# A change to a kernel

A Trainium2 kernel in raw Bass. Each change is traced through the code before it is run; then its result is given, and at the end why.

## The inputs

The reference program's inputs, by name, type and shape:

~~~text
L0_attn_x: float32 [2, 2048, 256]
L0_attn_ln_g: float32 [256]
L0_attn_ln_b: float32 [256]
L0_attn_W_in: float32 [256, 1024]
L0_attn_conv_w: float32 [512, 1, 4]
L0_attn_conv_b: float32 [512]
L0_attn_W_b: float32 [512, 16]
L0_attn_W_c: float32 [512, 16]
L0_attn_W_delta: float32 [512, 512]
L0_attn_b_delta: float32 [512]
L0_attn_log_A: float32 [512, 16]
L0_attn_Dp: float32 [512]
L0_attn_W_out: float32 [512, 256]
L0_ffn_rW1: float32 [256, 512]
L0_ffn_rb1: float32 [512]
L0_ffn_rW2: float32 [512, 4]
L0_ffn_rb2: float32 [4]
L0_ffn_We1: float32 [4, 256, 1024]
L0_ffn_be1: float32 [4, 1024]
L0_ffn_We2: float32 [4, 1024, 256]
L0_ffn_be2: float32 [4, 256]
L1_attn_Wq: float32 [256, 256]
L1_attn_bq: float32 [256]
L1_attn_Wk: float32 [256, 256]
L1_attn_bk: float32 [256]
L1_attn_Wv: float32 [256, 256]
L1_attn_bv: float32 [256]
L1_attn_Wo: float32 [256, 256]
L1_attn_bo: float32 [256]
L1_attn_Wqs: float32 [3, 16]
L1_attn_bqs: float32 [3]
L1_attn_Wks: float32 [3, 16]
L1_attn_bks: float32 [3]
L1_attn_Wvs: float32 [3, 16]
L1_attn_bvs: float32 [3]
L1_attn_temp: float32 []
L1_ffn_W1: float32 [256, 1024]
L1_ffn_b1: float32 [1024]
L1_ffn_W2: float32 [1024, 256]
L1_ffn_b2: float32 [256]
~~~

## The kernel

This version passes the check below. Parts that the changes do not touch are left out, as marked.

~~~python
from contextlib import ExitStack
import numpy as np
import concourse.bass as bass
from concourse import mybir
F32 = mybir.dt.float32
BF16 = mybir.dt.bfloat16
I32 = mybir.dt.int32
ALU = mybir.AluOpType
ACT = mybir.ActivationFunctionType
AX = mybir.AxisListType
P = 128
B, L, D = 2, 2048, 256
TOK = B * L
CH = 512
NCH = TOK // CH
CB = L // CH
# ... lines 17 to 19 left out
DB = DI // P
NS = 16
# ... lines 22 to 25 left out
NH = 16
HD = D // NH
# ... lines 28 to 36 left out
def at_least(engine, semaphore, value):
    if not (isinstance(value, int) and value <= 0):
        engine.wait_ge(semaphore, value)
def wait_alone(engine, passed, semaphore, value):
    at_least(engine, semaphore, value)
    engine.sem_inc(passed, 1)
def layer_norm(nc, dve, steps, c, src, dst, tmp, passed):
    done = [0]
    def step(last, alone=False):
# ... lines 46 to 51 left out
    stats, mv, ve, half, seed, r, t = tmp
    n = src.shape[1]
    for i in range(n):
        last = nc.vector.bn_stats(stats[:, i, :], src[:, i, :])
    step(last, alone=True)
    for i in range(n):
        last = nc.vector.bn_aggr(mv[:, i, :], stats[:, i, :])
# ... lines 59 to 63 left out
    for _ in range(3):
# ... lines 65 to 68 left out
        last = nc.vector.tensor_scalar(dst[:, i, :], src[:, i, :], mv[:, i, 0:1], r[:, i:i + 1],
                                       ALU.subtract, ALU.mult)
    step(last)
    assert done[0] == LN_STEPS
def norm_stats(nc, dve, steps, c, src, tmp, passed):
# ... lines 74 to 76 left out
        last = nc.vector.bn_stats(stats[:, i, :], src[:, i, :])
    last.then_inc(steps, 1)
    wait_alone(dve, passed, steps, c * NORM_STEPS + 1)
    for i in range(n):
        last = nc.vector.bn_aggr(mv[:, i, :], stats[:, i, :])
    last.then_inc(steps, 1)
def norm_apply(nc, done, src, dst, tmp):
    r, shift = tmp[5], tmp[6]
    for i in range(src.shape[1]):
        last = nc.scalar.activation(dst[:, i, :], src[:, i, :], ACT.Identity, scale=r[:, i:i + 1],
                                    bias=shift[:, i:i + 1])
    last.then_inc(done, 1)
def ln_buffers(sb, name):
    return (sb(name + "_stats", [P, TT, 6])[:], sb(name + "_mv", [P, TT, 2])[:],
# ... lines 91 to 109 stand in the diff
        w_bc3 = sb("w_bc3", [P, DB, 3 * 2 * NS])
        w_out = sb("w_out", [P, DB, D])
        cols = sb("cols", [P, a["cols"].shape[1]])
# ... lines 113 to 123 left out
        bqs = sb("bqs", [CX2, NH])
# ... lines 125 to 127 left out
            return cols[:, k:k + 1]
        xn_tok = sb("xn_tok", [P, TT, D])
# ... lines 130 to 145 stand in the diff
        sel = sb("sel", [6 * NS, 2 * NS], BF16)
        state = sb("state", [P, NS, DB])
# ... lines 148 to 175 left out
        ps = ctx.enter_context(nc.psum_tensor("ps1", [P, 8, CH], F32))
# ... lines 177 to 183 left out
        s = {n: sem(n) for n in names}
# ... lines 185 to 193 left out
        use = {key: i for i, key in enumerate(order)}
# ... lines 195 to 236 left out
        def _(sp):
# ... lines 238 to 266 left out
            def store_v(c):
                tok = bass.ds(c * CH, CH)
                for pair in range(2):
                    wait_read(sp, c, ("v_tok", pair))
                    sp.sem_inc(s["passed_sp"], 1)
                sp.dma_start(scr["v"][tok, :].rearrange("(s p) n -> p s n", p=P), v_tok)\
                    .then_inc(s["v_stored"], 16)
            def store_parts(c, i, name):
                wait_alone(sp, s["passed_sp"], s["parts_steps"], c * 8 + 4 * i + 4)
                for m in range(KD):
                    rows = bass.ds((c // CB) * D + m * P, P)
                    sp.dma_start(scr[name][rows, bass.ds(c % CB, 1), :, :].rearrange("p o i t -> p (o i) t"),
                                 parts[:, :, m, :]).then_inc(s[name + "_stored"], 16)
            def store_kb(c):
                wait_alone(sp, s["passed_sp"], s["kb_steps"], c * 5 + 5)
                sp.dma_start(scr["kb"][bass.ds((c // CB) * NH, NH), bass.ds(c % CB, 1), :, :]
                             .rearrange("p o i t -> p (o i) t"), kb_parts[:]).then_inc(s["kb_stored"], 16)
            def iteration(i):
                f, m, q = i + 1, i - 1, i - 2
                for n in range(NS):
# ... lines 287 to 295 left out
                        store_x2(q)
                    if n == 4 and inside(q):
# ... lines 298 to 303 stand in the diff
                        load_w1(m, 2 + (n - 8) // 2)
                    if n == 9 and inside(q):
# ... lines 306 to 315 left out
                        load_w2(i, 0)
                    if n == 15 and inside(f):
# ... lines 318 to 323 stand in the diff
            for t, name in mamba_loads[4:]:
                sp.dma_start(t[:], a[name]).then_inc(s["w_mamba"], 16)
            for t, name in moe_loads:
                sp.dma_start(t[:], a[name]).then_inc(s["w_moe"], 16)
            for t, src in moe_rows:
                sp.dma_start(t, src.partition_broadcast(P)).then_inc(s["w_moe"], 16)
# ... lines 330 to 333 left out
            for name, n in (("x2", 1), ("v", 1), ("q", 2), ("k", 2), ("kb", 1)):
                sp.wait_ge(s[name + "_stored"], 16 * n * chunks)
# ... lines 336 to 341 stand in the diff
                at_least(pe, s["bx_ready"], DB * (c * NS + n - 1))
                mm(ps[:, 2 + n % 2, :], sel[:, n:n + 1].to_broadcast([6 * NS, P]), bc3[:], start=True, stop=True)\
# ... lines 344 to 430 left out
            def base(c):
# ... lines 432 to 440 left out
            def up(c, e, half):
                pe.wait_ge(w1_loaded[e % 2], 16 * (c * 2 + e // 2 + 1))
                for i in range(4 * half, 4 * half + 4):
                    key = ("up", e, i)
                    wait_free(pe, c, key)
                    for k in range(KD):
# ... lines 447 to 452 stand in the diff
                wait_read(pe, c, ("up", e, HB - 2))
                wait_read(pe, c, ("up", e, HB - 1))
# ... lines 455 to 459 left out
                if DOWN_AFTER[at] is not None:
# ... lines 461 to 465 left out
                for i in range(2):
                    for k in range(HB):
# ... lines 468 to 474 stand in the diff
                    last = mm(bank(key)[0:rows], w[:, k, :], rhs[:, k, :],
                              start=k == 0, stop=k == KD - 1)
# ... lines 477 to 524 left out
            def key_bias(c, i):
# ... lines 526 to 529 left out
                mm(ps[0:NH, 4, :], bqs[:], cr, start=True, stop=True).then_inc(s["kb_mm"], 1)
            def iteration(i):
                f, m, q = i + 1, i - 1, i - 2
                if isinstance(i, int) and i == 1:
# ... lines 534 to 539 stand in the diff
                    if n == 1 and inside(m):
                        project_out(m)
# ... lines 542 to 590 left out
                    if n == 14 and inside(m):
                        base(m)
                    if inside(i) and n + 2 < NS:
                        broadcast(i, n + 2)
# ... lines 595 to 600 stand in the diff
        @block.scalar
        def _(act):
            fn = nc.scalar.activation
            def decays(c, n):
                for m in range(DB):
                    if n == 0 and m == 0:
                        act.wait_ge(s["delta_ready"], (c + 1) * 2)
                    at_least(act, s["h_ready"], (c * NS + n - 2) * DB + m + 1)
                    fn(decay[:, n % 2, m, :], delta[:, m, :], ACT.Exp,
                       scale=neg_a[:, n * DB + m:n * DB + m + 1]).then_inc(s["decay_ready"], 1)
            def y_begin(c):
                at_least(act, s["g_ready"], c)
                act.wait_ge(s["xb_ready"], (c + 1) * DB)
                for m in range(DB):
                    fn(y[:, m, :], xb[:, m, :], ACT.Copy, scale=col("d_skip", m)).then_inc(s["y_begun"], 1)
# ... lines 616 to 635 left out
            def silus(c):
                act.wait_ge(s["edge_added"], c + 1)
                for e in range(DB):
                    fn(xb[:, e, :], xb[:, e, :], ACT.Silu).then_inc(s["xb_ready"], 1)
# ... lines 640 to 644 left out
            def copy_delta(c, m):
# ... lines 646 to 650 left out
                src = ps[:, 5, :]
                fn(pre[:, m, :], src, ACT.Identity, bias=col("b_delta", m)).then_inc(s["pre_ready"], 1)
                fn(soft[:, m, :], src, ACT.Abs, bias=col("b_delta", m)).then_inc(s["abs_ready"], 1)
            def softplus(c):
                act.wait_ge(s["abs_ready"], (c + 1) * DB)
                for i in range(2):
                    half = slice(2 * i, 2 * i + 2)
                    fn(soft[:, half], soft[:, half], ACT.Exp, scale=-1.0).then_inc(s["soft_ready"], 1)
                for i in range(2):
                    half = slice(2 * i, 2 * i + 2)
# ... lines 661 to 791 left out
            iterations(act, iteration)
# ... lines 793 to 798 stand in the diff
            def conv(c, pair):
                for tap in range(TAPS - 1):
                    back = TAPS - 1 - tap
                    for j in range(2):
# ... lines 803 to 807 left out
                        v.scalar_tensor_tensor(xb[:, e, back:], ps[:, 4 + j, 0:CH - back], col("conv_w", tap * DB + e),
                                               xb[:, e, back:], ALU.mult, ALU.add).then_inc(s["conv_steps"], 1)
            def split_bc(c):
# ... lines 811 to 816 left out
                v.tensor_tensor(bc_rest, bc_f[:], bc3[:], ALU.subtract).then_inc(steps, 1)
# ... lines 818 to 821 left out
                v.tensor_tensor(bc3[4 * NS:, :], bc_rest[4 * NS:, :], bc_mid[4 * NS:, :],
                                ALU.subtract).then_inc(steps, 1)
            def deltas(c):
                at_least(dve, s["decay_ready"], c * NS * DB)
                for i in range(2):
                    half = slice(2 * i, 2 * i + 2)
# ... lines 828 to 833 left out
                for i in range(2):
                    half = slice(2 * i, 2 * i + 2)
# ... lines 836 to 844 left out
                v.tensor_tensor(ps[:, 0, :], du[:, m, :], ps[:, 2 + n % 2, :], ALU.mult).then_inc(s["bx_ready"], 1)
# ... lines 846 to 860 left out
                v.tensor_tensor(g[:], y[:], gate[:], ALU.mult).then_inc(s["g_ready"], 1)
# ... lines 862 to 903 left out
            def base(c):
                dve.wait_ge(s["down_read"], c * 2 * NE + 6)
                for j in (1, 0):
                    dve.wait_ge(s["base_mm"], 2 * c + 2 - j)
                    rows = x1_tok[:, 2 * j:2 * j + 2, :].rearrange("p s n -> p (s n)")
# ... lines 909 to 940 left out
            def split_bias(c):
                dve.wait_ge(s["kb_scaled"], c + 1)
                at_least(dve, s["kb_stored"], 16 * c)
                steps, at, part = s["kb_steps"], c * 5, [kb_parts[:, i, :] for i in range(3)]
# ... lines 945 to 951 left out
            def iteration(i):
                f, m, q = i + 1, i - 1, i - 2
                if isinstance(i, int) and i == 1:
                    dve.wait_ge(s["w_moe"], W_MOE)
                    v.tensor_scalar(wqs[CX_AT:, :], wqs[CX_AT:, :], -1.0, None, ALU.mult).then_inc(s["signs_set"], 1)
                    v.tensor_scalar(bqs[CX_AT:, :], bqs[CX_AT:, :], -1.0, None, ALU.mult).then_inc(s["signs_set"], 1)
                for n in range(NS):
# ... lines 959 to 989 left out
                    if n == 0 and inside(q):
                        down(q, NE - 1, 1)
# ... lines 992 to 997 stand in the diff
                        split_bias(q)
                    if n == 14 and inside(f):
# ... lines 1000 to 1005 stand in the diff
            v.memset(powers[:, 0], EPS).then_inc(s["powers_set"], 1)
# ... lines 1007 to 1012 left out
            v.tensor_scalar(neg_a[:], neg_a[:], -1.0, None, ALU.mult).then_inc(s["setup_dve"], 1)
# ... lines 1014 to 1017 left out
        def _(pool):
            def times_c(c, n):
                pool.wait_ge(c_loaded[n % C_RING], 16 * (c * (NS // C_RING) + n // C_RING + 1))
                pool.wait_ge(s["h_ready"], (c * NS + n + 1) * DB)
                pool.wait_ge(s["state_kept"], c * NS + n + 1)
                for m in range(DB):
                    last = nc.gpsimd.tensor_tensor(h[:, n % 2, m, :], h[:, n % 2, m, :],
                                                   c_sb[:, n % C_RING, :], ALU.mult)
                last.then_inc(s["hc_ready"], 1)
            def add_y(c, n):
# ... lines 1028 to 1030 left out
                else:
                    pool.wait_ge(s["y_added"], c * NS + n)
# ... lines 1033 to 1038 stand in the diff
                    pool.wait_ge(s["halo_set"], 1)
                else:
                    pool.wait_ge(s["tap_ready"], c * DB)
                for tap in range(TAPS - 1):
                    k = COL_AT["conv_w"] + tap * DB
                    nc.gpsimd.tensor_tensor(edge[:, tap, :, 0:TAPS - 1 - tap], halo[:, :, tap:],
                                            cols[:, k:k + DB].unsqueeze(2).to_broadcast([P, DB, TAPS - 1 - tap]),
                                            ALU.mult).then_inc(steps, 1)
# ... lines 1047 to 1061 left out
            def split(c, i, src, part):
                steps, at = s["parts_steps"], c * 8 + 4 * i
                if part == 0:
                    if i == 0:
                        wait_read(pool, c, ("q", 0))
                        wait_read(pool, c, ("q", 1))
                        wait_alone(pool, s["passed_pool"], s["k_stored"], 32 * c)
                    else:
                        pool.wait_ge(s["k_steps"], KD * c + KD)
                        wait_alone(pool, s["passed_pool"], s["q_stored"], 32 * c + 32)
                    nc.gpsimd.tensor_copy(parts[:, 0], src).then_inc(steps, 1)
                elif part == 1:
                    pool.wait_ge(steps, at + 1)
                    nc.gpsimd.tensor_tensor(src, src, parts[:, 0], ALU.subtract).then_inc(steps, 1)
                elif part == 2:
                    wait_alone(pool, s["passed_pool"], steps, at + 2)
                    nc.gpsimd.tensor_copy(parts[:, 1], src).then_inc(steps, 1)
                else:
                    pool.wait_ge(steps, at + 3)
                    nc.gpsimd.tensor_tensor(parts[:, 2], src, parts[:, 1], ALU.subtract).then_inc(steps, 1)
            def scale(name, c):
                stats, mv, ve, half, seed, r, shift = ln_tmp
# ... lines 1084 to 1086 left out
                nc.gpsimd.tensor_tensor(half, mv[:, :, 0], powers[:, 2], ALU.mult).then_inc(scaled, 1)
# ... lines 1088 to 1090 left out
                nc.gpsimd.tensor_tensor(shift, half, r, ALU.mult).then_inc(scaled, 1)
            def iteration(i):
                f, m, q = i + 1, i - 1, i - 2
                for n in range(NS):
# ... lines 1095 to 1103 left out
                        add_y(i, n)
                    if n == 1 and inside(f):
# ... lines 1106 to 1111 stand in the diff
                        split(q, 1, k_f[:], n - 9)
            pool.wait_ge(s["powers_set"], 3)
# ... lines 1114 to 1144 stand in the diff
    back = 1
    while S_BANK[(i - back) % PER_HEAD] != S_BANK[i]:
        back += 1
    return i - back
def turn_use(step, half):
    at = PAIR * step + half
    if step > FOLD_STEP:
        at += 1
    if step > TURN_STEP:
        at += 1
# ... lines 1155 to 1186 stand in the diff
        x3 = sb("x3", [P, TT, D])
        x3b = sb("x3b", [P, TT, D])
        x3T = sb("x3T", [P, KD, CH])
        hid = sb("hid_f", [P, HB, CH])
        ysum = sb("ysum", [P, TT, D])
# ... lines 1192 to 1246 stand in the diff
            def store_y(c):
                sp.wait_ge(s["ln4_steps"], (c + 1) * LN_STEPS)
                sp.dma_start(out[bass.ds(c * CH, CH), :].rearrange("(s p) n -> p s n", p=P), ysum[:])\
# ... lines 1250 to 1252 left out
            with sp.Fori(0, chunks // 2) as r:
                for j in range(2):
                    c = 2 * r + j
                    wait_alone(sp, s["passed_sp"], s["bias_added"], c + 1)
                    load_x2((c + 2) & (NCH - 1), j)
                    store_y(c)
            sp.wait_ge(s["y_stored"], 16 * chunks)
            for j in range(2):
                sp.wait_ge(x2_loaded[j], 16 * (chunks // 2 + 1))
            for j in range(ROT):
                sp.wait_ge(stack_loaded[j], (heads // ROT + (j < 3)) * STACK_DMAS)
            sp.wait_ge(neg_loaded[0], 16 * (heads // ROT + 1))
            sp.wait_ge(s["neg_stored"], 16 * (heads + 1))
        @block.tensor
        def _(pe):
            mm = nc.tensor.matmul
            def slot(n):
                return M_AT + PAIR * n
            def max_free(use):
                at_least(pe, s["max_read"], use - PAIR + 1)
            def max_pair(use, side, turn, j, t, half):
                if t == 0 and half == 0:
                    pe.wait_ge(stack_loaded[j], (turn + 1) * STACK_DMAS)
                max_free(use)
                for i in range(PAIR):
                    k = PAIR * half + i
                    last = mm(ps[:, slot(side) + i, :], qs[0:K_MAX, j, t * P:(t + 1) * P],
                              ks[0:K_MAX, j, k * CH:(k + 1) * CH], start=True, stop=True)
                last.then_inc(s["max_mm"], 1)
            def turn_max(use, side, u):
                pe.wait_ge(s["max_ready"], u + 1)
                max_free(use)
                nc.tensor.transpose(ps[0:KT, slot(side), 0:P], row_max[:], ident[:]).then_inc(s["max_mm"], 1)
            def scores(u, j, step, qc):
                i = step * STEP + qc
                at_least(pe, s["probs_ready"], u * PER_HEAD + earlier(i) + 1 + CREDIT)
                mm(ps[:, S_BANK[i], :], ks[0:K_ALL, j, step * P:(step + 1) * P],
                   qs[0:K_ALL, j, qc * CH:(qc + 1) * CH], start=True, stop=True).then_inc(s["scores_mm"], 1)
            def values(u, j, step):
                if step == 0:
                    pe.wait_ge(s["v_staged"], u + 1)
                    at_least(pe, s["av_copied"], u)
                pe.wait_ge(s["probs_ready"], u * PER_HEAD + (step + 1) * STEP + CREDIT)
# ... lines 1296 to 1298 left out
                last.then_inc(s["av_mm"], 1)
            def turn_values(use, side, u):
                pe.wait_ge(s["av_copied"], u + 1)
# ... lines 1302 to 1305 left out
                last.then_inc(s["max_mm"], 1)
            def next_max(u, r, j, step, half, use, side):
                if step < KT // 2:
                    max_pair(use, side, r + (j + 1) // ROT, (j + 1) % ROT, KT // 2 + step, half)
                else:
                    max_pair(use, side, r + (j + 2) // ROT, (j + 2) % ROT, step - KT // 2, half)
            def step_of(u, r, j, step, use, side):
                if step == 0:
                    pe.wait_ge(neg_loaded[j], 16 * (r + 1))
                scores(u, j, step, 0)
                next_max(u, r, j, step, 0, use, side)
                scores(u, j, step, 1)
# ... lines 1318 to 1332 stand in the diff
                for j in range(ROT):
                    u = r * ROT + j
                    base = M_BASE + u * M_PER_HEAD
                    values(u, j, 0)
                    for step in range(2, KT):
                        at = turn_use(step, 0)
                        step_of(u, r, j, step, base + at, (M_BASE + at) % 2)
                        if step == TURN_STEP:
                            turn_max(base + TURN_USE, (M_BASE + TURN_USE) % 2, u + 1)
                        values(u, j, step - 1)
                    base = M_BASE + (u + 1) * M_PER_HEAD
# ... lines 1344 to 1406 left out
        def _(act):
# ... lines 1408 to 1418 left out
            act.sem_inc(s["probs_ready"], CREDIT)
# ... lines 1420 to 1432 left out
            act.wait_ge(s["weights"], 96)
# ... lines 1434 to 1454 left out
        def _(dve):
            v = nc.vector
            def slot(n):
                return M_AT + PAIR * n
            def max_pair(use, side, u, t, half):
                if t == 0 and half == 0:
                    at_least(dve, s["max_ready"], u)
                dve.wait_ge(s["max_mm"], use + 1)
# ... lines 1463 to 1482 stand in the diff
                v.reciprocal(inv[:], o[:, :, :, HD]).then_inc(s["inv_ready"], 1)
                dve.wait_ge(s["inv_ready"], u + 1)
                b, hd = h0
                v.tensor_tensor(o_all[:, bass.ds(b * KT, KT), bass.ds(hd * HD, HD)]
                                .rearrange("p (g t) n -> p t g n", t=TT),
                                o[:, :, :, 0:HD],
                                inv[:].unsqueeze(3).to_broadcast([P, TT, QC, HD]), ALU.mult)\
                    .then_inc(s["max_read"], 1)
            def step_of(u, step, use, side):
# ... lines 1492 to 1512 stand in the diff
                for quad in range(quads):
                    for j in range(ROT):
                        hd = quad * ROT + j
                        u = b * NH + hd
                        base = M_BASE + u * M_PER_HEAD
                        for step in range(2, KT):
# ... lines 1519 to 1527 stand in the diff
                        normalise(base + FOLD_USE, (M_BASE + FOLD_USE) % 2, u, (b, hd))
            dve.wait_ge(s["max_read"], M_BASE + heads * M_PER_HEAD + FOLD_USE + 1)
            def stage_o(c, chunk):
                at_least(dve, s["o_turned"], c)
                v.tensor_copy(o_tok[:], o_all[:, bass.ds(chunk * TT, TT), :]).then_inc(s["o_staged"], 1)
# ... lines 1533 to 1542 left out
            def norm4(c):
                dve.wait_ge(s["down_mm"], c + 1)
# ... lines 1545 to 1555 left out
            with dve.Fori(0, chunks - 1) as c:
                norm3(c + 1)
                stage_o(c + 2, (c + 2) & (NCH - 1))
                norm4(c)
            norm4(chunks - 1)
# ... lines 1561 to 1579 stand in the diff
                        hd = quad * ROT + j
                        stage(b * NH + hd, b, hd, j)
            pool.wait_ge(s["weights"], 96)
            with pool.Fori(0, chunks // 2) as r:
# ... lines 1584 to 1599 left out
def lay_out(i):
    def blocks(w):
        return np.ascontiguousarray(w.reshape(-1, P, w.shape[1]).transpose(1, 0, 2))
    def column(b):
# ... lines 1604 to 1629 left out
    for j, (n, rots) in enumerate((("v", (2, 1)), ("k", (1, 2)))):
        for side, rot in enumerate(rots):
            for comp in range(C3):
                row = (comp + rot) % C3
# ... lines 1634 to 1641 left out
    for side in range(2):
        for hd in range(NH):
# ... lines 1644 to 1657 left out
def kernel(**inputs):
# ... lines 1659 to 1663 left out
    a = {n[3:]: nc.dram_tensor(n, w.shape, mybir.dt.from_np(w.dtype), kind="ExternalInput").ap()
# ... lines 1665 to 1671 stand in the diff
~~~

## The check

Each version is built for the chip and then run in the instruction-level simulator with its race detector on. The run must end, and the outputs must be finite and agree with the reference within bounds. A version can fail by a data race, a semaphore race, a deadlock, NaN or inf, wrong values, a read of memory that it has not written, or a refusal by the build. The simulator fills memory that was never written with NaN and refuses most reads of bytes that still belong to an earlier tile.

## Change 1, to the kernel above

~~~diff
--- before.py
+++ after.py
@@ -91,19 +91,106 @@
             sb(name + "_ve", [P, TT])[:], sb(name + "_half", [P, TT])[:],
             sb(name + "_seed", [P, TT], I32)[:], sb(name + "_r", [P, TT])[:],
             sb(name + "_t", [P, TT])[:])
+HEADS = B * NH
+QC = L // CH
+KT = L // P
+STEP = QC
+PER_HEAD = KT * STEP
+PAIR = 2
+S_BANKS = 3
+S_BANK = [i % S_BANKS for i in range(PER_HEAD - 4)] + [0, 1, 0, 1]
+M_AT = 3
+AV_BANK = 7
+PRE_TILES = KT + KT // 2
+TURN_STEP = KT // 2
+FOLD_STEP = 1
+M_PER_HEAD = PAIR * KT + 2
+TURN_0 = PAIR * (KT + 2)
+M_FIRST = PAIR * PRE_TILES + 1
+M_BASE = M_FIRST - 1
+CREDIT = S_BANKS + 1
+ROT = 4
+STACK = 6 * HD
+K_MAX = STACK + 3
+K_ALL = K_MAX + 2
+VW = 2 * HD
+Q_PARTS = (0, 0, 1, 0, 2, 1)
+K_PARTS = (0, 1, 0, 2, 0, 1)
+STACK_DMAS = 16 * (2 * 6 + 1)
+START = {(NCH, 8): 6, (NCH, 9): 6, (NCH, 10): 6, (NCH, 11): 4, (NCH, 12): 2, (NCH, 13): 2, (NCH, 14): 4,
+         (NCH, 15): 4, (NCH + 1, 2): 3, (NCH + 1, 3): 4, (NCH + 1, 4): 2, (NCH + 1, 9): M_FIRST - 43}
+START_BANK = 2
+class Shared:
+    def __init__(self, nc, ctx):
+        def sb(name, shape, dt=F32):
+            return ctx.enter_context(nc.sbuf_tensor(name, shape, dt))
+        def sem(name):
+            return ctx.enter_context(nc.semaphore(name))
+        self.ident = sb("ident", [P, P])
+        self.stacks = sb("stacks", [P, 2 * ROT * L], BF16)
+        self.qs = self.stacks[:, 0:ROT * L].rearrange("p (j t) -> p j t", j=ROT)
+        self.ks = self.stacks[:, ROT * L:].rearrange("p (j t) -> p j t", j=ROT)
+        self.vals = sb("vals", [P, B * KT * D])
+        self.v_all = self.vals[:].rearrange("p (t n) -> p t n", n=D)
+        self.heads_v = sb("heads_v", [P, ROT * KT * VW])
+        self.vh = self.heads_v[:].rearrange("p (j t n) -> p j t n", j=ROT, t=KT)
+        self.tile_max = sb("tile_max", [P, KT, PAIR])
+        self.row_max = sb("row_max", [P, KT])
+        self.neg = sb("neg", [KT, P])
+        self.neg_parts = sb("neg_parts", [KT, 2, P], BF16)
+        names = "v_loaded max_mm max_read max_ready neg_steps neg_stored v_staged setup ones_set".split()
+        self.sems = {n: sem(n) for n in names}
+        self.stack_loaded = [sem(f"stack_loaded{j}") for j in range(ROT)]
+        self.neg_loaded = [sem(f"neg_loaded{j}") for j in range(ROT)]
+def load_stack(sp, sh, scr, head, j):
+    rows = bass.ds(head * HD, HD)
+    for i in range(6):
+        for dst, name, part in ((sh.qs, "q", Q_PARTS[i]), (sh.ks, "k", K_PARTS[i])):
+            sp.dma_start(dst[i * HD:(i + 1) * HD, j, :].rearrange("p (j t) -> p j t", t=CH),
+                         scr[name][rows, :, part, :]).then_inc(sh.stack_loaded[j], 16)
+    sp.dma_start(sh.ks[STACK:K_MAX, j, :].rearrange("p (j t) -> p j t", t=CH),
+                 scr["kb"][bass.ds(head, 1), :, :, :].rearrange("o j p t -> p (o j) t"))\
+        .then_inc(sh.stack_loaded[j], 16)
+def load_values(sp, sh, scr, b):
+    sp.dma_start(sh.v_all[:, b * KT:(b + 1) * KT, :],
+                 scr["v"][b * L:(b + 1) * L, :].rearrange("(t p) n -> p t n", p=P)).then_inc(sh.sems["v_loaded"], 16)
+def load_neg(sp, sh, scr, passed, u, j):
+    sp.wait_ge(sh.sems["neg_steps"], 3 * u + 3)
+    sp.dma_start(scr["neg"][j].rearrange("i (q p) -> q i p", p=P), sh.neg_parts[:])\
+        .then_inc(sh.sems["neg_stored"], 16)
+    wait_alone(sp, passed, sh.sems["neg_stored"], 16 * (u + 1))
+    sp.dma_start(sh.qs[K_MAX:K_ALL, j, :], scr["neg"][j]).then_inc(sh.neg_loaded[j], 16)
+def row_maxima(nc, dve, sh, use):
+    dve.wait_ge(sh.sems["max_read"], use)
+    nc.vector.tensor_reduce(sh.row_max[:], sh.tile_max[:], AX.X, ALU.max).then_inc(sh.sems["max_ready"], 1)
+def negate(nc, dve, sh, src, use, u):
+    s = sh.sems
+    dve.wait_ge(s["max_mm"], use + 1)
+    at_least(dve, s["neg_steps"], 3 * u)
+    nc.vector.tensor_scalar(sh.neg[:], src, -1.0, None, ALU.mult).then_inc(s["max_read"], 1)
+    dve.wait_ge(s["max_read"], use + 1)
+    at_least(dve, s["neg_stored"], 16 * u)
+    nc.vector.tensor_copy(sh.neg_parts[:, 0, :], sh.neg[:]).then_inc(s["neg_steps"], 1)
+    dve.wait_ge(s["neg_steps"], 3 * u + 1)
+    nc.vector.tensor_tensor(sh.neg_parts[:, 1, :], sh.neg[:], sh.neg_parts[:, 0, :], ALU.subtract)\
+        .then_inc(s["neg_steps"], 2)
+def stage_values(nc, sh, j, b, hd):
+    nc.gpsimd.tensor_copy(sh.vh[:, j, :, 0:HD], sh.v_all[:, bass.ds(b * KT, KT), bass.ds(hd * HD, HD)])\
+        .then_inc(sh.sems["v_staged"], 1)
 SLOT_OF_DOWN = [7, 8, 9, 10, 12, 13, 16, 16]
 DOWN_BANK = [4, 5, 4, 5, 4, 4, 5, 4]
 DOWN_AFTER = [None, None, 0, 1, 2, 4, 3, 5]
 SLOT_OF_UP = [6, 7, 8, 9, 10, 11, 14, 15]
 C_RING = 2
 SIDE = [6, 7, 1]
-def mamba_moe_qkv(nc, a, scr, chunks=NCH):
+def mamba_moe_qkv(nc, a, scr, sh, chunks=NCH):
     with ExitStack() as ctx:
         def sb(name, shape, dt=F32):
             return ctx.enter_context(nc.sbuf_tensor(name, shape, dt))
         def sem(name):
             return ctx.enter_context(nc.semaphore(name))
-        ident = sb("ident", [P, P])
+        ident = sh.ident
+        blocks_of = sh.stacks[:].bitcast(F32)
         part_rows = sb("part_rows", [3 * 2 * NS, 2 * NS])
         w_in = sb("w_in", [P, KD, 2 * DI])
         w_delta = sb("w_delta", [P, DB, DI])
@@ -130,16 +217,16 @@
         xnT = sb("xnT", [P, KD, CH])
         halo = sb("halo", [P, DB, TAPS - 1])
         edge = sb("edge", [P, TAPS - 1, DB, TAPS - 1])
-        pre = sb("pre", [P, DB, CH])
-        xb = sb("xb", [P, DB, CH])
+        xb = sh.vals[:, 2 * CH * DB:3 * CH * DB].rearrange("p (b t) -> p b t", b=DB)
+        pre = sh.vals[:, 3 * CH * DB:].rearrange("p (b t) -> p b t", b=DB)
         soft = sb("soft", [P, DB, CH])
-        delta = sb("delta", [P, DB, CH])
-        du = sb("du", [P, DB, CH])
+        delta = blocks_of[:, 2 * CH * DB:3 * CH * DB].rearrange("p (b t) -> p b t", b=DB)
+        du = blocks_of[:, 3 * CH * DB:].rearrange("p (b t) -> p b t", b=DB)
         gate = sb("gate", [P, DB, CH])
         g = gate
-        y = sb("y_sum", [P, DB, CH])
-        decay = sb("decay", [P, 2, DB, CH])
-        h = sb("h", [P, 2, DB, CH])
+        y = sh.heads_v[:].rearrange("p (b t) -> p b t", b=DB)
+        decay = blocks_of[:, 0:2 * CH * DB].rearrange("p (a b t) -> p a b t", a=2, b=DB)
+        h = sh.vals[:, 0:2 * CH * DB].rearrange("p (a b t) -> p a b t", a=2, b=DB)
         c_sb = sb("c_sb", [P, C_RING, CH])
         bc_f = sb("bc_f", [6 * NS, CH])
         bc3 = sb("bc3", [6 * NS, CH], BF16)
@@ -298,6 +385,10 @@
                         store_v(q)
                     if n == 7 and inside(i + 2):
                         load_x(i + 2)
+                    if n == 5 and isinstance(i, int) and i == chunks:
+                        first_loads()
+                    if n == 5 and isinstance(i, int) and i == chunks + 1:
+                        load_neg(sp, sh, scr, s["passed_sp"], 0, 0)
                     if n == 8 and inside(q):
                         store_parts(q, 0, "q")
                     if n in (8, 10) and inside(m):
@@ -318,6 +409,15 @@
                         wait_alone(sp, s["passed_sp"], s["c_stored"], 16 * (f + 1))
                         load_c(f, 0)
                         load_c(f, 1)
+            def first_loads():
+                sp.wait_ge(sh.sems["setup"], 2)
+                for name, n in (("q", 2), ("k", 2), ("kb", 1)):
+                    sp.wait_ge(s[name + "_stored"], 16 * n * CB)
+                for u in range(3):
+                    load_stack(sp, sh, scr, u, u)
+                sp.wait_ge(s["y_added"], chunks * NS)
+                sp.wait_ge(s["v_stored"], 16 * CB)
+                load_values(sp, sh, scr, 0)
             for t, name in mamba_loads[:4]:
                 sp.dma_start(t[:], a[name]).then_inc(s["w_mamba"], 16)
             load_x(0)
@@ -336,6 +436,30 @@
         @block.tensor
         def _(pe):
             mm = nc.tensor.matmul
+            begun, quota = [0], [0]
+            def start_head(k):
+                first = sh.sems
+                if k == 0:
+                    pe.wait_ge(s["bx_ready"], chunks * NS * DB)
+                at_least(pe, first["max_read"], k)
+                if k == TURN_0:
+                    pe.wait_ge(first["max_ready"], 1)
+                    nc.tensor.transpose(ps[0:KT, START_BANK, 0:P], sh.row_max[:], ident[:]).then_inc(first["max_mm"], 1)
+                    return
+                t, half = divmod(k - (k > TURN_0), PAIR)
+                j, row = divmod(t, KT)
+                if row == 0 and half == 0:
+                    pe.wait_ge(sh.stack_loaded[j], STACK_DMAS)
+                for i in range(PAIR):
+                    at = PAIR * half + i
+                    last = mm(ps[:, START_BANK + i, :], sh.qs[0:K_MAX, j, row * P:(row + 1) * P],
+                              sh.ks[0:K_MAX, j, at * CH:(at + 1) * CH], start=True, stop=True)
+                last.then_inc(first["max_mm"], 1)
+            def spare():
+                if quota[0] > 0:
+                    start_head(begun[0])
+                    begun[0] += 1
+                    quota[0] -= 1
             def broadcast(c, n):
                 if n == 0:
                     pe.wait_ge(s["bc_steps"], c * 5 + 5)
@@ -447,6 +571,7 @@
                         last = mm(bank(key), e_w1[:, e % 2, k, i * P:(i + 1) * P], x1T[:, k, :],
                                   start=k == 0, stop=k == KD - 1)
                     full(last, key)
+                    spare()
             def down(c, e, pair):
                 at = 2 * e + pair
                 pe.wait_ge(w2_loaded[e % 2], 16 * (c * 2 + e // 2 + 1))
@@ -468,7 +593,9 @@
                         last = mm(ps[:, DOWN_BANK[at], i * D:(i + 1) * D],
                                   hid[:, k, (2 * pair + i) * P:(2 * pair + i + 1) * P],
                                   e_w2[:, e % 2, k, :], start=k == 0, stop=k == HB - 1)
-                last.then_inc(s["down_mm"], 1)
+                    if i == 1:
+                        last.then_inc(s["down_mm"], 1)
+                    spare()
             def project(c, key, w, rhs, rows=P):
                 wait_free(pe, c, key)
                 for k in range(KD):
@@ -534,6 +661,7 @@
                     pe.wait_ge(s["w_moe"], W_MOE)
                     pe.wait_ge(s["signs_set"], 2)
                 for n in range(NS):
+                    quota[0] = START.get((i, n), 0) if isinstance(i, int) else 0
                     if n == 0 and inside(q):
                         down(q, NE - 1, 0)
                         down(q, NE - 1, 1)
@@ -595,6 +723,8 @@
                     if n == 15 and inside(f):
                         broadcast(f, 0)
                         broadcast(f, 1)
+                    while quota[0] > 0:
+                        spare()
             pe.wait_ge(s["w_mamba"], W_MAMBA)
             pe.wait_ge(s["setup_dve"], 5)
             iterations(pe, iteration)
@@ -793,6 +923,26 @@
         @block.vector
         def _(dve):
             v = nc.vector
+            begun = [0]
+            def set_stacks():
+                dve.wait_ge(s["h_ready"], chunks * NS * DB)
+                v.memset(sh.qs[STACK:, :, :], 1.0).then_inc(sh.sems["setup"], 1)
+                v.memset(sh.ks[STACK:, :, :], 1.0).then_inc(sh.sems["setup"], 1)
+            def start_head(k):
+                first = sh.sems
+                if k == TURN_0:
+                    negate(nc, dve, sh, ps[0:KT, START_BANK, 0:P], k, 0)
+                    return
+                t, half = divmod(k - (k > TURN_0), PAIR)
+                row = t % KT
+                if k == PAIR * KT:
+                    dve.wait_ge(first["max_ready"], 1)
+                dve.wait_ge(first["max_mm"], k + 1)
+                v.tensor_reduce(sh.tile_max[:, row, half:half + 1],
+                                ps[:, START_BANK:START_BANK + PAIR, :].rearrange("p a n -> p (a n)"),
+                                AX.X, ALU.max).then_inc(first["max_read"], 1)
+                if k == PAIR * KT - 1:
+                    row_maxima(nc, dve, sh, PAIR * KT)
             def norm0_stats(c):
                 dve.wait_ge(s["x_loaded"], 16 * (c + 1))
                 norm_stats(nc, dve, s["ln0_steps"], c, xn_tok[:], ln_tmp, s["passed_dve"])
@@ -992,6 +1142,8 @@
                         norm2_stats(q)
                     if n == 6 and inside(m):
                         weigh(m)
+                    if n == 3 and isinstance(i, int) and i == chunks:
+                        set_stacks()
                     if n == 4 and inside(f):
                         conv(f, 0)
                     if n == 9 and inside(q):
@@ -1000,6 +1152,9 @@
                         split_bc(f)
                     if n == 15 and inside(f):
                         deltas(f)
+                    for _ in range(START.get((i, n), 0) if isinstance(i, int) else 0):
+                        start_head(begun[0])
+                        begun[0] += 1
             v.memset(halo[:], 0.0).then_inc(s["halo_set"], 1)
             v.memset(state[:], 0.0).then_inc(s["setup_dve"], 1)
             v.memset(beats[:], 0.0).then_inc(s["setup_dve"], 1)
@@ -1033,6 +1188,14 @@
                 for m in range(DB):
                     last = nc.gpsimd.tensor_tensor(y[:, m, :], y[:, m, :], h[:, n % 2, m, :], ALU.add)
                 last.then_inc(s["y_added"], 1)
+            def first_values():
+                pool.wait_ge(s["g_ready"], chunks)
+                nc.gpsimd.memset(sh.vh[:, :, :, HD:], 0.0).then_inc(sh.sems["ones_set"], 1)
+                pool.wait_ge(sh.sems["ones_set"], 1)
+                nc.gpsimd.memset(sh.vh[:, :, :, HD:HD + 1], 1.0).then_inc(sh.sems["ones_set"], 1)
+                pool.wait_ge(sh.sems["v_loaded"], 16)
+                for j in range(ROT):
+                    stage_values(nc, sh, j, 0, j)
             def mix_edge(c):
                 steps, at = s["edge_steps"], c * EDGE_STEPS
                 if isinstance(c, int) and c == 0:
@@ -1106,6 +1269,8 @@
                         mix_edge(f)
                     if n == 6 and inside(f):
                         add_edge(f)
+                    if n == 8 and isinstance(i, int) and i == chunks:
+                        first_values()
                     if 4 <= n < 8 and inside(q):
                         split(q, 0, q_f[:], n - 4)
                     if 9 <= n < 13 and inside(q):
@@ -1114,31 +1279,6 @@
             scale("ln0", 0)
             pool.wait_ge(s["setup_dve"], 5)
             iterations(pool, iteration)
-HEADS = B * NH
-QC = L // CH
-KT = L // P
-STEP = QC
-PER_HEAD = KT * STEP
-PAIR = 2
-S_BANKS = 3
-S_BANK = [i % S_BANKS for i in range(PER_HEAD - 4)] + [0, 1, 0, 1]
-M_AT = 3
-AV_BANK = 7
-PRE_TILES = KT + KT // 2
-TURN_STEP = KT // 2
-FOLD_STEP = 1
-M_PER_HEAD = PAIR * KT + 2
-TURN_0 = PAIR * (KT + 2)
-M_FIRST = PAIR * PRE_TILES + 1
-M_BASE = M_FIRST - 1
-CREDIT = S_BANKS + 1
-ROT = 4
-STACK = 6 * HD
-K_MAX = STACK + 3
-K_ALL = K_MAX + 2
-VW = 2 * HD
-Q_PARTS = (0, 0, 1, 0, 2, 1)
-K_PARTS = (0, 1, 0, 2, 0, 1)
 def earlier(i):
     if i < 0:
         return i
@@ -1155,32 +1295,26 @@
     return at
 FOLD_USE = PAIR * (FOLD_STEP + 1)
 TURN_USE = PAIR * (TURN_STEP + 1) + 1
-def attention_ffn(nc, a, scr, out, heads=HEADS, chunks=NCH):
+def attention_ffn(nc, a, scr, out, sh, heads=HEADS, chunks=NCH):
     batches, quads = heads // NH, NH // ROT
     with ExitStack() as ctx:
         def sb(name, shape, dt=F32):
             return ctx.enter_context(nc.sbuf_tensor(name, shape, dt))
         def sem(name):
             return ctx.enter_context(nc.semaphore(name))
-        ident = sb("ident2", [P, P])
+        ident = sh.ident
+        qs, ks, vh, v_all = sh.qs, sh.ks, sh.vh, sh.v_all
+        tile_max, row_max = sh.tile_max, sh.row_max
         wo = sb("wo", [P, KD, D])
         w1 = sb("w1", [P, KD, HB * P])
         w2 = sb("w2", [P, HB, D])
         b1 = sb("b1", [P, HB])
         bo = sb("bo", [P, D])
         b2 = sb("b2", [P, D])
-        v_all = sb("v_all", [P, B * KT, D])
         o_all = sb("o_all", [P, B * KT, D])
-        qs = sb("qs", [P, ROT, L], BF16)
-        ks = sb("ks", [P, ROT, L], BF16)
-        vh = sb("vh", [P, ROT, KT, VW])
         probs = sb("probs", [P, 2, QC, CH])
         av = sb("av", [P, CH])
         inv = sb("inv", [P, TT, QC])
-        tile_max = sb("tile_max", [P, KT, PAIR])
-        row_max = sb("row_max", [P, KT])
-        neg = sb("neg", [KT, P])
-        neg_parts = sb("neg_parts", [KT, 2, P], BF16)
         xr = sb("xr", [P, 2, TT, D])
         o_tok = sb("o_tok", [P, TT, D])
         oT = sb("oT", [P, KD, CH])
@@ -1192,55 +1326,29 @@
         y = sb("y", [P, 2, TT, D])
         ln_tmp = ln_buffers(sb, "lnf")
         ps = ctx.enter_context(nc.psum_tensor("ps2", [P, 8, CH], F32))
-        names = """loads v_loaded weights setup max_mm max_read max_ready neg_steps neg_stored
-            v_staged scores_mm probs_ready av_mm av_copied inv_ready
+        names = """weights scores_mm probs_ready av_mm av_copied inv_ready
             bias_added o_staged o_turned oT_ready wo_mm r_ready ln3_steps x3_turned x3T_ready
             x3b_ready up_mm hid_ready down_mm sum_ready ln4_steps y_stored
             passed_sp passed_dve passed_pool""".split()
         s = {n: sem(n) for n in names}
-        stack_loaded = [sem(f"stack_loaded{j}") for j in range(ROT)]
-        neg_loaded = [sem(f"neg_loaded{j}") for j in range(ROT)]
+        s.update(sh.sems)
+        stack_loaded, neg_loaded = sh.stack_loaded, sh.neg_loaded
         x2_loaded = [sem(f"x2_loaded{j}") for j in range(2)]
-        STACK_DMAS = 16 * (2 * 6 + 1)
         block = ctx.enter_context(nc.Block())
         @block.sync
         def _(sp):
-            def load_stack(u, j, slots):
-                if slots is not None:
-                    wait_alone(sp, s["passed_sp"], s["scores_mm"], slots)
-                head = u & (HEADS - 1)
-                rows = bass.ds(head * HD, HD)
-                for i in range(6):
-                    for dst, name, part in ((qs, "q", Q_PARTS[i]), (ks, "k", K_PARTS[i])):
-                        sp.dma_start(dst[i * HD:(i + 1) * HD, j, :].rearrange("p (j t) -> p j t", t=CH),
-                                     scr[name][rows, :, part, :]).then_inc(stack_loaded[j], 16)
-                sp.dma_start(ks[STACK:K_MAX, j, :].rearrange("p (j t) -> p j t", t=CH),
-                             scr["kb"][bass.ds(head, 1), :, :, :].rearrange("o j p t -> p (o j) t"))\
-                    .then_inc(stack_loaded[j], 16)
-            def load_neg(u, j):
-                sp.wait_ge(s["neg_steps"], 3 * u + 3)
-                sp.dma_start(scr["neg"][j].rearrange("i (q p) -> q i p", p=P), neg_parts[:])\
-                    .then_inc(s["neg_stored"], 16)
-                wait_alone(sp, s["passed_sp"], s["neg_stored"], 16 * (u + 1))
-                sp.dma_start(qs[K_MAX:K_ALL, j, :], scr["neg"][j]).then_inc(neg_loaded[j], 16)
-            sp.wait_ge(s["setup"], 4)
-            sp.dma_start(ident[:], a["ident"]).then_inc(s["loads"], 16)
-            for u in range(3):
-                load_stack(u, u, None)
-            for b in range(B):
-                sp.dma_start(v_all[:, b * KT:(b + 1) * KT, :],
-                             scr["v"][b * L:(b + 1) * L, :].rearrange("(t p) n -> p t n", p=P))\
-                    .then_inc(s["v_loaded"], 16)
+            for b in range(1, B):
+                load_values(sp, sh, scr, b)
             for t, name in ((wo, "wo"), (w1, "w1"), (w2, "w2"), (b1, "b1")):
                 sp.dma_start(t[:], a[name]).then_inc(s["weights"], 16)
             for t, name in ((bo, "bo"), (b2, "b2")):
                 sp.dma_start(t[:], a[name].partition_broadcast(P)).then_inc(s["weights"], 16)
-            load_neg(0, 0)
             with sp.Fori(0, heads // ROT) as r:
                 for j in range(ROT):
                     u = r * ROT + j
-                    load_neg(u + 1, (j + 1) % ROT)
-                    load_stack(u + 3, (j + 3) % ROT, u * PER_HEAD + 1)
+                    load_neg(sp, sh, scr, s["passed_sp"], u + 1, (j + 1) % ROT)
+                    wait_alone(sp, s["passed_sp"], s["scores_mm"], u * PER_HEAD + 1)
+                    load_stack(sp, sh, scr, (u + 3) & (HEADS - 1), (j + 3) % ROT)
             def load_x2(c, j):
                 sp.dma_start(xr[:, j], scr["x2"][bass.ds(c * CH, CH), :].rearrange("(s p) n -> p s n", p=P))\
                     .then_inc(x2_loaded[j], 16)
@@ -1318,15 +1426,7 @@
                 scores(u, j, step, 2)
                 next_max(u, r, j, step, 1, use + 1, 1 - side)
                 scores(u, j, step, 3)
-            pe.wait_ge(s["loads"], 16)
-            n = 0
-            for t in range(PRE_TILES):
-                for half in range(PAIR):
-                    max_pair(n, n % 2, 0, t // KT, t % KT, half)
-                    n += 1
-                if n == TURN_0:
-                    turn_max(n, n % 2, 0)
-                    n += 1
+            n = M_FIRST
             step_of(0, 0, 0, 0, n, n % 2)
             step_of(0, 0, 0, 1, n + 2, n % 2)
             def four_heads(r):
@@ -1463,20 +1563,6 @@
                 v.tensor_reduce(tile_max[:, t, half:half + 1],
                                 ps[:, slot(side):slot(side) + PAIR, :].rearrange("p a n -> p (a n)"),
                                 AX.X, ALU.max).then_inc(s["max_read"], 1)
-            def row_maxima(use, u):
-                dve.wait_ge(s["max_read"], use)
-                v.tensor_reduce(row_max[:], tile_max[:], AX.X, ALU.max).then_inc(s["max_ready"], 1)
-            def negate(use, side, u):
-                dve.wait_ge(s["max_mm"], use + 1)
-                at_least(dve, s["neg_steps"], 3 * u)
-                v.tensor_scalar(neg[:], ps[0:KT, slot(side), 0:P], -1.0, None, ALU.mult)\
-                    .then_inc(s["max_read"], 1)
-                dve.wait_ge(s["max_read"], use + 1)
-                at_least(dve, s["neg_stored"], 16 * u)
-                v.tensor_copy(neg_parts[:, 0, :], neg[:]).then_inc(s["neg_steps"], 1)
-                dve.wait_ge(s["neg_steps"], 3 * u + 1)
-                v.tensor_tensor(neg_parts[:, 1, :], neg[:], neg_parts[:, 0, :], ALU.subtract)\
-                    .then_inc(s["neg_steps"], 2)
             def normalise(use, side, u, h0):
                 dve.wait_ge(s["max_mm"], use + 1)
                 o = ps[:, slot(side), :].rearrange("p (t g n) -> p t g n", g=QC, n=VW)
@@ -1492,21 +1578,7 @@
                 ahead, t = (u + 1, KT // 2 + step) if step < KT // 2 else (u + 2, step - KT // 2)
                 for half in range(PAIR):
                     max_pair(use + half, (side + half) % 2, ahead, t, half)
-            v.memset(qs[STACK:, :, :], 1.0).then_inc(s["setup"], 1)
-            v.memset(ks[STACK:, :, :], 1.0).then_inc(s["setup"], 1)
-            v.memset(vh[:, :, :, HD:], 0.0).then_inc(s["setup"], 1)
-            dve.wait_ge(s["setup"], 3)
-            v.memset(vh[:, :, :, HD:HD + 1], 1.0).then_inc(s["setup"], 1)
-            n = 0
-            for t in range(PRE_TILES):
-                for half in range(PAIR):
-                    max_pair(n, n % 2, t // KT, t % KT, half)
-                    n += 1
-                if t == KT - 1:
-                    row_maxima(n, 0)
-                if n == TURN_0:
-                    negate(n, n % 2, 0)
-                    n += 1
+            n = M_FIRST
             step_of(0, 0, n, n % 2)
             step_of(0, 1, n + 2, n % 2)
             with dve.Fori(0, batches) as b:
@@ -1519,9 +1591,9 @@
                             at = turn_use(step, 0)
                             step_of(u, step, base + at, (M_BASE + at) % 2)
                             if step == TURN_STEP - 1:
-                                row_maxima(base + turn_use(step, 1) + 1, u + 1)
+                                row_maxima(nc, dve, sh, base + turn_use(step, 1) + 1)
                             if step == TURN_STEP:
-                                negate(base + TURN_USE, (M_BASE + TURN_USE) % 2, u + 1)
+                                negate(nc, dve, sh, ps[0:KT, slot((M_BASE + TURN_USE) % 2), 0:P], base + TURN_USE, u + 1)
                         base = M_BASE + (u + 1) * M_PER_HEAD
                         step_of(u + 1, 0, base, M_BASE % 2)
                         step_of(u + 1, 1, base + 2, M_BASE % 2)
@@ -1561,19 +1633,12 @@
         @block.gpsimd
         def _(pool):
             def stage(u, b, hd, j):
-                free = (u - ROT + 1) * KT
-                wait_alone(pool, s["passed_pool"], s["av_mm"], free)
-                column = bass.ds(hd * HD, HD)
-                nc.gpsimd.tensor_copy(vh[:, j, :, 0:HD],
-                                      v_all[:, bass.ds(b * KT, KT), bass.ds(hd * HD, HD)])\
-                    .then_inc(s["v_staged"], 1)
-            pool.wait_ge(s["setup"], 4)
-            pool.wait_ge(s["v_loaded"], 32)
-            for j in range(ROT):
-                stage(j, 0, j, j)
+                wait_alone(pool, s["passed_pool"], s["av_mm"], (u - ROT + 1) * KT)
+                stage_values(nc, sh, j, b, hd)
             with pool.Fori(1, quads) as quad:
                 for j in range(ROT):
                     stage(quad * ROT + j, 0, quad * ROT + j, j)
+            pool.wait_ge(s["v_loaded"], 32)
             with pool.Fori(1, batches) as b:
                 with pool.Fori(0, quads) as quad:
                     for j in range(ROT):
@@ -1665,7 +1730,9 @@
          for n, w in arrays.items()}
     out = nc.dram_tensor("out_y", [TOK, D], F32, kind="ExternalOutput").ap()
     scr = {n: nc.dram_tensor("scratch_" + n, shape, dt).ap() for n, (shape, dt) in SCRATCH.items()}
-    mamba_moe_qkv(nc, a, scr)
-    attention_ffn(nc, a, scr, out)
+    with ExitStack() as ctx:
+        sh = Shared(nc, ctx)
+        mamba_moe_qkv(nc, a, scr, sh)
+        attention_ffn(nc, a, scr, out, sh)
     r = run_bass_kernel_spmd(nc, [arrays], core_ids=[0])
     return r.results[0]["out_y"].reshape(B, L, D)
~~~

### Trace

1. Hunks in order.
- Constants move up. New `START`, `START_BANK = 2`, and `Shared` (ident, stacks, vals, heads_v, maxima, neg; nine named semaphores including `ones_set`, plus `stack_loaded`, `neg_loaded`). Helpers move out of phase two.
- Phase-one buffers become aliases: `decay/delta/du` in `stacks` (fp32 view), `h/xb/pre` in `vals`, `y` in `heads_v`.
- SP: `first_loads` at (chunks, 5), `load_neg(0,0)` at (chunks+1, 5).
- PE: `start_head`/`spare` on PSUM banks 2 and 3, called from `up`, `down` and the end of each slot.
- DVE: `set_stacks` at (chunks, 3), `start_head` per `START`.
- Pool: `first_values` at (chunks, 8).
- Phase two loses its own tiles, ident load, memsets, prologue maxima and first stagings. The wait `v_loaded` 32 moves to before the batch-1 loop.

2. Shapes. NCH = 8, CB = 4, KT = 16, HD = 16, STACK = 96, K_MAX = 99, K_ALL = 101. `w_out` and the four-block halves in `softplus` give DB = 4.
- `stacks`: 16384 bf16 = 8192 fp32 = 4·CH·DB. `decay` [0,4096) is exactly `qs`; `delta` and `du` [4096,8192) are `ks`.
- `vals`: 8192 fp32. `h` [0,4096) is batch 0 of `v_all`; `xb` and `pre` are batch 1.
- `heads_v`: 4·16·32 = 2048 = DB·CH.
The sizes match, and phase one grows only by about half a KiB of maxima and neg tiles. Memset start partition 96 is a quadrant start.

3. Counts. The listed quotas are 6+6+6+4+2+2+4+4 = 34 in iteration 8 and 3+4+2 = 9 in iteration 9, total 43. M_FIRST = 49, so the last quota is 6 and k runs 0..48. TURN_0 = 36. For k = 48, t = 47//2 = 23 = PRE_TILES−1. `max_mm` and `max_read` both end at 49, which is the `n = M_FIRST` where phase two resumes. `max_ready` is 1, `neg_steps` 3, `neg_stored` 16, `v_staged` 4, as the removed prologue left them. `setup` reaches 2 and SP waits for 2.

4. Can `set_stacks` overwrite `qs`/`ks` rows 96+ while the scan still uses `decay`, `delta`, `du`? It waits `h_ready >= 8·16·4 = 512`.
- `decay` is written by ACT and consumed by the scan that raises `h_ready`, so the last scan has finished.
- ACT reads `delta` in `decays`, and those activations feed the scan. The wait on `decay_ready` in the scan is left out.
- `du` is read by DVE in the line raising `bx_ready`. Its product in bank 0 feeds the scan; that wait is also left out.
The dataflow puts all of these before the final `h_ready`. SP's stack loads sit behind `setup >= 2`, so they inherit that order and also follow the memsets on rows 96..98 that the `kb` DMA overwrites.

5. Are the scratch reads in `first_loads` ordered after batch 0's stores? It waits `q_stored >= 128`, `k_stored >= 128`, `kb_stored >= 64`, `v_stored >= 64`. At (8, 5), q = 6, and stores of chunks 0..5 have been issued. The question is whether different increments could meet 128. `split` makes Pool wait `k_stored >= 32c` and `q_stored >= 32c+32`. `parts` is rewritten only after those waits, and each store waits `parts_steps`. So chunk 4's q store follows k of chunk 3 complete, which follows q of chunk 3 complete. The value 128 is reached only by chunks 0..3. `kb` is chained the same way by `at_least(kb_stored, 16*c)` before `kb_steps`. For `v`, `store_v` waits for `v_tok` to be rewritten, and the writer's wait on `v_stored` is left out.

6. `load_values(0)` writes over `h`. SP waits `y_added >= 128`, so the last `add_y` has read `h`, and `times_c` had waited `state_kept` before that. Batch 1 (`xb`, `pre`) is loaded only in the next block. Both are closed by those waits and the block boundary.

7. `first_values` writes over `y`. It waits `g_ready >= 8`, raised by the last reader `g = y·gate`. The two memsets are chained by `ones_set >= 1`. `stage_values` writes columns 0:HD, disjoint from the memsets, after `v_loaded >= 16`, and only one DMA is on that semaphore in phase one. `ones_set` 2 is never waited; the first reader of `vh` is `values` in the next block, so the block boundary orders it.

8. Phase two, `v_loaded`: the second DMA is issued after the boundary, and Pool waits 32 before any b = 1 staging. Quads 1..3 read batch 0 only, which landed before Pool's phase-one wait of 16.

9. PSUM banks 2 and 3. The earlier users are `broadcast` (PE) and the `bx_ready` product (DVE). k = 0 waits `bx_ready >= 512`. In iteration 8, `inside(i)` and `inside(f)` fail, so no broadcast follows. `DOWN_BANK` uses 4 and 5 and `SIDE` uses 6, 7, 1. Each PE step k waits `max_read >= k` and each DVE step waits `max_mm >= k+1`, so the single bank pair alternates strictly. k = 36 waits `max_ready >= 1`; `negate` raises `max_read` to 37 after its PSUM read. `spare` falls only between closed accumulation groups in other banks.

10. `tile_max` reuse. k = 32 rewrites row 0 after `max_ready >= 1`, and `row_maxima` waited `max_read >= 32`. Head 1 reads wait `stack_loaded[1] >= 208`. Slot 2 is waited in phase two with turn 0, also 208. Rows 99..100 from `load_neg` are disjoint from the rows 0:99 that the matmuls read.

11. Deadlock?
- SP at (8, 5) waits on `setup`, from DVE (8, 3), and on `y_added`, from the tail of chunk 7. Neither needs SP work after slot 5.
- `negate` is k = 36, the third step of (9, 2), ahead of SP's `load_neg` at (9, 5).
- PE `spare` in mid-slot waits for DVE's read of k−1, which DVE issues at the end of its slot n. A cycle needs DVE work earlier in slot n to depend on PE work after the second `spare`. `down_mm` is incremented before the `spare` at i = 1. At i = 0 the `spare` precedes it, but DVE's printed `down` and `base` calls sit at slots 0 and near 14. The slot placement on both engines is left out.

12. `ident` is now phase one's tile; its load is in the omitted lists. The removed `loads` wait is covered by PE's `w_mamba` wait if the load is in that list, which is not printed.

13. Weighing. No printed line yields a certain fault; the counts agree and each alias has a covering wait. Remaining risks are the PE/DVE interleave of step 11 and the same-engine `du` read of step 4, both resting on omitted lines. The riskiest new access is the memset over `decay/delta/du`, closed by `dve.wait_ge(s["h_ready"], chunks * NS * DB)`. The version is expected to pass.

Verdict before the run: it passes the check (chance of passing: 60 in 100).

### Result

The version passed the check. It also gave the right result on a Trainium2 chip.

## Why change 1 passed

A near version failed with a data race:

~~~text
RaceCondition: Serialization hazard (Pool instruction with Q7 core 6 writing SBUF partitions 96-111 then Pool instruction with Q7 core 0 writing SBUF partitions 96-111): the earlier instruction is Pool instruction #1225 and engine Pool is only synchronized with Pool instructions through #1224 when the current instruction issues; two Q7 cores both reading, or both writing, the same 16 SBUF partitions at the same time can corrupt data and hang the Pool engine (seen on trn2 hardware). Make the Pool engine wait for the earlier instruction's completion before it issues the current one.
Earlier instruction:
[cut]
~~~

From that version to this one:

~~~diff
--- before.py
+++ after.py
@@ -139,5 +139,5 @@
         self.neg = sb("neg", [KT, P])
         self.neg_parts = sb("neg_parts", [KT, 2, P], BF16)
-        names = "v_loaded max_mm max_read max_ready neg_steps neg_stored v_staged setup".split()
+        names = "v_loaded max_mm max_read max_ready neg_steps neg_stored v_staged setup ones_set".split()
         self.sems = {n: sem(n) for n in names}
         self.stack_loaded = [sem(f"stack_loaded{j}") for j in range(ROT)]
@@ -925,4 +925,8 @@
             v = nc.vector
             begun = [0]
+            def set_stacks():
+                dve.wait_ge(s["h_ready"], chunks * NS * DB)
+                v.memset(sh.qs[STACK:, :, :], 1.0).then_inc(sh.sems["setup"], 1)
+                v.memset(sh.ks[STACK:, :, :], 1.0).then_inc(sh.sems["setup"], 1)
             def start_head(k):
                 first = sh.sems
@@ -1139,4 +1143,6 @@
                     if n == 6 and inside(m):
                         weigh(m)
+                    if n == 3 and isinstance(i, int) and i == chunks:
+                        set_stacks()
                     if n == 4 and inside(f):
                         conv(f, 0)
@@ -1183,13 +1189,9 @@
                     last = nc.gpsimd.tensor_tensor(y[:, m, :], y[:, m, :], h[:, n % 2, m, :], ALU.add)
                 last.then_inc(s["y_added"], 1)
-            def set_stacks():
-                pool.wait_ge(s["h_ready"], chunks * NS * DB)
-                nc.gpsimd.memset(sh.qs[STACK:, :, :], 1.0).then_inc(sh.sems["setup"], 1)
-                nc.gpsimd.memset(sh.ks[STACK:, :, :], 1.0).then_inc(sh.sems["setup"], 1)
             def first_values():
                 pool.wait_ge(s["g_ready"], chunks)
-                nc.gpsimd.memset(sh.vh[:, :, :, HD:], 0.0).then_inc(sh.sems["setup"], 1)
-                pool.wait_ge(sh.sems["setup"], 3)
-                nc.gpsimd.memset(sh.vh[:, :, :, HD:HD + 1], 1.0).then_inc(sh.sems["setup"], 1)
+                nc.gpsimd.memset(sh.vh[:, :, :, HD:], 0.0).then_inc(sh.sems["ones_set"], 1)
+                pool.wait_ge(sh.sems["ones_set"], 1)
+                nc.gpsimd.memset(sh.vh[:, :, :, HD:HD + 1], 1.0).then_inc(sh.sems["ones_set"], 1)
                 pool.wait_ge(sh.sems["v_loaded"], 16)
                 for j in range(ROT):
@@ -1268,6 +1270,4 @@
                     if n == 6 and inside(f):
                         add_edge(f)
-                    if n == 3 and isinstance(i, int) and i == chunks:
-                        set_stacks()
                     if n == 8 and isinstance(i, int) and i == chunks:
                         first_values()
~~~

The aliasing in phase one holds because each new writer there waits for the old tenant: `h_ready >= chunks * NS * DB` (512) before the memsets over `decay/delta/du`, `y_added >= 128` before `load_values` over `h`, `g_ready >= 8` before the memset over `y`.

The weakest place was the choice of engine for `set_stacks`. Its operands `sh.qs[STACK:, :, :]` and `sh.ks[STACK:, :, :]` start at partition 96. The deciding rule is in the message: two Q7 cores must not write the same 16 partitions at once. Cores are counted from the operand's start partition, so a Pool instruction starting at 96 gives partitions 96-111 to core 0, and one starting at 0 gives them to core 6. The Trainium skill, "GPSIMD Engine Reference", adds that consecutive Pool instructions are no barrier between cores.

In the near version these memsets ran on Pool behind only `h_ready`, which says nothing about Pool's own previous instruction. The later instruction has core 0 on partitions 96-111, so it starts at 96, and the two memsets are the only printed Pool instructions that do; the `qs` memset comes first. The earlier instruction is cut from the message; #1225 is likely the full-height Pool write issued just before it.

This version issues both as `v.memset` on DVE. The new Pool writes that remain (`sh.vh`, `stage_values`) start at partition 0, so each core keeps its own partitions. `ones_set` follows from the move: it keeps Pool's chain off DVE's `setup` count.

The trace in hindsight. Steps 4, 6 and 7 decided it, and step 13 named the right access. The trace missed the engine question: step 2 checked only that 96 is a quadrant start, and step 7 cleared `stage_values` beside the second memset by disjoint columns, never noting that all start at partition 0.

Three steps hold a slip, none of which decides the result. Step 2 gives the growth of phase one as about half a KiB, but `tile_max`, `row_max`, `neg` and `neg_parts` take 128 + 64 + 512 + 512 = 1216 bytes per partition, about 1.2 KiB. Step 5 counts the stores of chunks 0..5 at (8, 5), but `store_v(q)` stands at `n == 4`, so the `v` store of chunk 6 has been issued too. Step 11 speaks of DVE's printed `base` call, but the printed `base(m)` at `n == 14` is PE's, and DVE's call is left out. Steps 4, 5, 11 and 12 rested on left-out lines; step 2 inferred DB = 4; steps 6 to 8 assumed that the block boundary orders the phases. The pass settles these for the check: the PE/DVE interleave did not deadlock, and no race was reported on `du`, `v_stored` or `ident`.

To carry over. A wait on another engine's semaphore gives that order only if that engine's signal is itself ordered after the earlier Pool instruction's completion.
